# A change to a kernel

A Trainium2 kernel in raw Bass. Each change is traced through the code before it is run; then its result is given, and at the end why.

## The kernel

This version passes the check below. Parts that the changes do not touch are left out, as marked.

~~~python
import concourse.bass as bass
from concourse import mybir
from contextlib import ExitStack
def kernel_body(
    nc: bass.Bass,
    x: bass.AP,
    src: bass.AP,
    dst: bass.AP,
    edge_attr: bass.AP,
    edge_type: bass.AP,
    edge_weight: bass.AP,
    W1n: bass.AP,
# ... lines 13 to 27 left out
):
    f32 = mybir.dt.float32
    bf16 = mybir.dt.bfloat16
    i32 = mybir.dt.int32
# ... lines 32 to 34 left out
    P = 128
    N, F = x.shape
    E, DE = edge_attr.shape
    R, B = w_comp.shape
    H = W1n.shape[1]
    SLOPE, EPS = 0.1, 1e-5
    assert F == 64 and H == P and DE * 4 == P and B == 4 and 2 * F == P
# ... lines 42 to 44 left out
    assert NB == 2 * PAIRS and PAIRS % 2 == 1
    J = 4
    ST = P * J
# ... lines 48 to 53 stand in the diff
    TILES = FULL + 1
    V = 2
    HALF = BODY // V
    TURN = 2 * HALF
    LAST = FULL // V
    LOOPS = LAST // TURN
    assert LAST * V == FULL and LAST == LOOPS * TURN + HALF and BODIES == 2 * LOOPS + 1
    CH, REST = 5, 3
    CHUNKS = (NB - REST) // CH + 1
    assert CH * (CHUNKS - 1) + REST == NB and REST <= CH and CH * F <= 512
    EARLY = 3
    RC = FULL // P
# ... lines 66 to 74 stand in the diff
        def sb(name, shape, dt=f32):
            return ctx.enter_context(nc.sbuf_tensor(name, shape, dt))
        def pb(name, shape, dt=f32):
            return ctx.enter_context(nc.psum_tensor(name, shape, dt))
        def sem(name):
            return ctx.enter_context(nc.semaphore(name))
# ... lines 81 to 84 left out
        work_i = work[:, :].bitcast(i32)
        onehot_x = work[:, 0 : J * P].rearrange("p (j n) -> p j n", j=J)
        at_w = J * P
        msg = work[:, at_w : at_w + 2 * V * J * F].rearrange("p (r q f) -> p r q f", r=2, f=F)
        at_w += 2 * V * J * F
        onehot = work[:, at_w : at_w + 2 * V * J * P].rearrange("p (r q n) -> p r q n", r=2, n=P)
# ... lines 91 to 98 left out
        assert at_w + 2 * CH <= NB * F - P
        DST, SRC, TYPE, WEIGHT = range(4)
        RCH = RC + 2
        raw_lists = acc[:, 1, 0 : 4 * RCH * ST].rearrange("p (n c e) -> p n c e", n=4, c=RCH)
        int_lists = acc[:, 1, 0 : 3 * RCH * ST].bitcast(i32).rearrange("p (n c e) -> p n c e", n=3, c=RCH)
        src_turned = acc[:, 1, 4 * RCH * ST : 4 * RCH * ST + TILES * J].bitcast(i32).rearrange("p (t j) -> p t j", j=J)
        at_terms = 4 * RCH * ST + TILES * J
# ... lines 106 to 109 left out
        rows = sb("rows", [P, BODY, J, F])
        attr = sb("attr", [P, 2, HALF, V * J * DE])
        src_ix = sb("src_ix", [P, BODY, J], i32)
        rel = sb("rel", [P, TILES + 1, J])
# ... lines 114 to 119 stand in the diff
        hid = sb("hid", [P, 2, 2 * P])
        low_pair = low[:, :, :].rearrange("p k n -> p (k n)")
        hid_pair = hid[:, :, :].rearrange("p k n -> p (k n)")
        rel_pairs = rel[:, :, :].rearrange("p (q t) j -> p q (t j)", t=V)
        ident = sb("ident", [P, P])
# ... lines 125 to 137 left out
        W1e_d = sb("W1e_d", [P, 2, P])
# ... lines 139 to 157 left out
        base = sb("base", [P, TILES])
# ... lines 159 to 169 left out
        ps_T = pb("ps_T", [P, 512])
        ps_z = pb("ps_z", [P, 512])
# ... lines 172 to 175 left out
        ps_fin = pb("ps_fin", [P, 512])
# ... lines 177 to 200 left out
        list_taken = sem("list_taken")
# ... lines 202 to 224 left out
        node_out = sem("node_out")
        table_ready = sem("table_ready")
# ... lines 227 to 236 stand in the diff
        mm2_done = sem("mm2_done")
        msg_ready = [[sem(f"msg_ready{l}_{v}") for v in range(V)] for l in range(2)]
# ... lines 239 to 244 left out
        scattered = [[sem(f"scattered{l}_{v}") for v in range(V)] for l in range(2)]
        added = [[sem(f"added{l}_{v}") for v in range(V)] for l in range(2)]
# ... lines 247 to 262 left out
        def is_fixed(p):
            return isinstance(p, int)
# ... lines 265 to 270 left out
        def width(p):
            return 1 if is_fixed(p) and p == LAST else V
# ... lines 273 to 323 left out
        ZERO_FIRST, CAST_FIRST, PARTS_AT, REL_W_FIRST = 2, 27, 12, 17
# ... lines 325 to 330 left out
        NODE_STORES = PAIRS // 2 + 1
        TILE_GATHERS = 16 * J
        @block.sync
        def _(sp):
# ... lines 335 to 342 left out
            def load_list(n, a):
                o = raw_lists if n == WEIGHT else int_lists
                sp.dma_start(
                    o[:, n, 0:RC, :], a[0 : RC * P * ST].rearrange("(c p e) -> p c e", c=RC, p=P)
                ).then_inc(list_loaded[n], 16)
                sp.dma_start(
                    o[0:R_REST, n, RC, :], a[RC * P * ST : FULL * ST].rearrange("(p e) -> p e", e=ST)
                ).then_inc(list_loaded[n], 16)
                sp.dma_start(
# ... lines 352 to 358 stand in the diff
            rel_main = (CHUNKS - 1) * CH * P * R
            rel_chunks = rel_table[0:rel_main].rearrange("(c b p r) f -> c p b (r f)", b=CH, p=P, r=R)
            rel_last = rel_table[rel_main:].rearrange("(b p r) f -> p b (r f)", p=P, r=R)
            out_chunks = out[0 : (CHUNKS - 1) * CH * P, :].rearrange("(c b p) f -> c p b f", b=CH, p=P)
            def store_rel(c):
                parts = [(b, b + 1) for b in range(REST)] if is_fixed(c) else [(0, CH)]
                for lo, hi in parts:
                    sp.wait_ge(rel_staged, c * CH + hi)
                    sp.sem_inc(loads_begun, 1)
                    table = rel_last if is_fixed(c) else rel_chunks[c]
# ... lines 369 to 378 left out
                sp.dma_start(out_chunks[c], x_sb[:, bass.ds(c * CH, CH), :]).then_inc(s_out, 16)
            def layer0_loads():
# ... lines 381 to 393 stand in the diff
                sp.reg_mov(done, 0)
                with sp.Fori(0, BODIES - 1) as i:
                    sp.wait_ge(added[1][1], i * HALF + (HALF + ADD_LEAD[1]))
                    next_chunk(sp, done, limit, i + 1, store_out)
            for o, a in SCALE_CONSTS:
# ... lines 399 to 405 stand in the diff
                load_list(n, a)
            sp.wait_ge(s_b2e, 1)
            for q in range(V * J):
# ... lines 409 to 423 left out
        def _(pool):
            nc.gpsimd.memset(W1n_d[:], 0.0).then_inc(s_zero, 1)
            nc.gpsimd.memset(W1e_d[:], 0.0).then_inc(s_zero, 1)
            nc.gpsimd.memset(W2e_d[:], 0.0).then_inc(s_zero, 1)
            nc.gpsimd.memset(x_sb[:, NB - 1, :], 0.0).then_inc(s_zero, 1)
            nc.gpsimd.memset(ident[:], 0.0).then_inc(s_pool, 1)
            nc.gpsimd.iota(iota_i, pattern=[[1, P]], base=0, channel_multiplier=0).then_inc(s_pool, 1)
# ... lines 431 to 437 left out
            nc.gpsimd.memset(rel[:, FULL:, :], -1.0).then_inc(s_pads, 1)
            nc.gpsimd.memset(enorm[:, FULL:, :], 0.0).then_inc(s_pads, 1)
# ... lines 440 to 447 left out
            def cast(n, c):
                if c == 0:
                    pool.wait_ge(list_loaded[n], 16 * 3)
                rows_c, m = ((P, ST), (R_REST, ST), (1, TAIL_P * J))[max(0, c - RC + 1)]
                nc.gpsimd.tensor_copy(
                    raw_lists[0:rows_c, n, c, 0:m], int_lists[0:rows_c, n, c, 0:m]
                ).then_inc(dst_cast if n == DST else lists_cast, 1)
            for q in range(PAIRS):
                if q == 0:
                    pool.wait_ge(s_x_first, 16)
                if q == FIRST // 2:
                    pool.wait_ge(s_x, 16)
# ... lines 460 to 465 stand in the diff
                    cast((q - CAST_FIRST) // RCH, (q - CAST_FIRST) % RCH)
            def gather(l, t):
                table = (node_table, rel_table)[l]
                if l == 1:
                    lists = row_ix
# ... lines 471 to 483 stand in the diff
                    ).then_inc(gathered[l][t % BODY], 16)
            for l in range(2):
                ready, count = ((table_ready, 16 * NODE_STORES), (table2_ready, 16 * (CHUNKS - 1 + REST)))[l]
                pool.wait_ge(ready, count)
# ... lines 488 to 492 left out
        def _(act):
# ... lines 494 to 500 left out
            def node_copy(q, k):
                act.wait_ge(node_T, q + 1)
                nc.scalar.copy(node_xT[k], node_psT[k][:, 0:P]).then_inc(node_copied, 1)
# ... lines 504 to 512 left out
                    node_lower(i * 2 + k, k)
                    node_copy(i * 2 + (k + 2), k)
            node_lower(PAIRS - 3, 0)
# ... lines 516 to 537 stand in the diff
                    low_pair, ps_z[:, :], ACT.Identity, bias=b1e_low[:], scale=SLOPE
                ).then_inc(low_ready, 1)
# ... lines 540 to 552 stand in the diff
                    enorm[:, bass.ds(k * BODY, n), :].rearrange("p t j -> p (t j)"),
                ).then_inc(weights_staged, 1)
            copied, rooted, limit = (act.alloc_register(f"act_{n}") for n in ("copied", "rooted", "limit"))
            tabled = act.alloc_register("act_tabled")
            def root(count, n):
                act.wait_ge(var_ready, count)
                of_blocks = var[:, 0:n]
                nc.scalar.activation(of_blocks, of_blocks, ACT.Sqrt, bias=eps_c[:], scale=1.0 / F).then_inc(std_ready, 1)
            def copy_blocks(l, c, halves):
# ... lines 562 to 566 left out
                nc.scalar.copy(to_turn, acc[:, 0, bass.ds(c * (CH * P), CH * P)]).then_inc(block_copied[l], 1)
            def copy0(c, halves):
# ... lines 569 to 573 left out
                act.sem_inc(root_tables, 1)
# ... lines 575 to 584 left out
            def rel_copies(c, part=None):
                lo, hi = part or (0, blocks_in(c))
                if lo == 0:
                    n = blocks_in(c)
                    act.wait_ge(normed[0], c + 1)
                    nc.scalar.copy(x_sb[:, bass.ds(c * CH, n), :], fresh[:, 0:n, :]).then_inc(x_kept, 1)
                    act.wait_ge(table2_ready, c * 16)
                    act.sem_inc(copies_begun, 1)
                def turned(b):
                    act.wait_ge(x_turned, c * CH + (b + 1))
                    nc.scalar.copy(xT[:, b % 2, :], ps_xT[0:F, :]).then_inc(xT_ready, 1)
                turned(lo)
                for b in range(lo, hi):
                    if b + 1 < hi:
                        turned(b + 1)
                    act.wait_ge(rel_made, c * CH + (b + 1))
                    nc.scalar.copy(rel_rows[:, b, :], ps_rel[b % 2][:, :]).then_inc(rel_staged, 1)
# ... lines 602 to 606 left out
            for n, o in ((SRC, src_turned), (WEIGHT, enorm)):
                for c, bank in enumerate(list_banks):
                    act.wait_ge(list_turned, n * 4 + c + 1)
# ... lines 610 to 626 stand in the diff
                    if u == NORM_AFTER:
                        next_chunk(act, rooted, limit, k, roots0)
# ... lines 629 to 631 left out
            with act.Fori(0, LOOPS) as i:
                for h in range(2):
                    half_of_layer0(i * 2 + h, [i * TURN + (h * HALF + u) for u in range(HALF)])
                    next_chunk(act, copied, limit, i * 2 + (h + 1), lambda c: copy0(c, i * 2 + (h + 1)))
            first = LAST - HALF
            step(first)
            next_chunk(act, rooted, limit, BODIES - 1, roots0)
            step(first + 1)
            next_chunk(act, tabled, limit, BODIES - 1, rel_copies)
            step(first + 2)
# ... lines 642 to 647 left out
            act.wait_ge(msg_ready[0][0], LAST + 1 + MSG_LEAD)
# ... lines 649 to 651 left out
            def half_of_layer1(i, h):
                act.wait_ge(msg_ready[1][1], i * TURN + ((h + 1) * HALF + MSG_LEAD))
# ... lines 654 to 664 left out
        def _(dve):
            steps = [0]
            def link(ins):
                steps[0] += 1
                ins.then_inc(s_dve, 1)
                dve.wait_ge(s_dve, steps[0])
# ... lines 671 to 688 left out
            def take_part(t):
                link(nc.vector.tensor_copy(b2e_parts[:, t, :], (b2e_res if t else b2e_f)[:]))
                if t == 2:
                    dve.sem_inc(s_b2e, 1)
# ... lines 693 to 703 left out
            def rel_add(b):
                link(nc.vector.tensor_tensor(rel_w[:], rel_w[:], rel_terms, ALU.add))
                if b == B - 1:
                    dve.sem_inc(rel_w_ready, 1)
            def span(v, c):
                if v == 0 and c == 0:
                    dve.wait_ge(dst_cast, RCH)
                rows_c, m = ((P, ST), (R_REST, ST), (1, TAIL_P * J))[max(0, c - RC + 1)]
# ... lines 712 to 738 left out
            link(nc.vector.tensor_scalar(spans_i[:, :, 1], spans_i[:, :, 1], 7, None, ALU.logical_shift_right))
# ... lines 740 to 743 left out
            first_of, furthest = (bank[0:1, 0:FULL].rearrange("o (q t) -> o q t", t=V) for bank in ps_span)
            link(nc.vector.tensor_copy(base[:], ps_span[1][:, 0:TILES]))
            of_pairs = base[0:1, 0:FULL].rearrange("o (q t) -> o q t", t=V)
            nc.vector.tensor_tensor(control[:, 0:LAST, 0], of_pairs[:, :, 0], of_pairs[:, :, 1], ALU.add)
            nc.vector.tensor_copy(control[:, 0:LAST, 3], furthest[:, :, 0])
            nc.vector.tensor_copy(control[:, 0:LAST, 1:3], first_of)
            nc.vector.tensor_copy(control[:, LAST, 0:1], ps_span[1][0:1, FULL:TILES])
            nc.vector.tensor_copy(control[:, LAST, 3:4], ps_span[1][0:1, FULL:TILES])
            link(nc.vector.tensor_copy(control[:, LAST, 1:2], ps_span[0][0:1, FULL:TILES]))
            link(nc.vector.tensor_copy(base[:], ps_span[0][:, 0:TILES]))
            def relative(o, turned, t, n):
# ... lines 755 to 761 stand in the diff
            for c, bank in enumerate(list_banks):
                dve.wait_ge(list_turned, c + 1)
                n = min(P, FULL - c * P)
                turned = bank[:, :].rearrange("p (j t) -> p t j", j=J)
# ... lines 766 to 772 stand in the diff
            nc.vector.tensor_reduce(
                final_f[:, 0 : BODIES - 1], base[0:1, 0 : FULL - BODY].rearrange("o (i u) -> o i u", u=BODY),
                axis=AX.X, op=ALU.min)
            nc.vector.tensor_reduce(final_f[:, BODIES - 1 : BODIES], base[0:1, FULL - BODY : early], axis=AX.X, op=ALU.min)
            link(nc.vector.tensor_reduce(final_f[:, BODIES:], base[0:1, early:], axis=AX.X, op=ALU.min))
            step = 1
            while step < BODIES + 1:
                n = BODIES + 1 - step
                link(nc.vector.tensor_tensor(later_least[:, 0:n], final_f[:, 0:n], final_f[:, step:], ALU.min))
                link(nc.vector.tensor_copy(final_f[:, 0:n], later_least[:, 0:n]))
                step *= 2
            link(nc.vector.tensor_scalar(chunk_ends, iota_f[0:1, 0 : CHUNKS - 1], float(CH * P), float(CH * P), ALU.mult, ALU.add))
            link(nc.vector.tensor_tensor(
                is_below,
                final_f[:, 1:].rearrange("o (i c) -> o i c", c=1).to_broadcast([1, BODIES, CHUNKS - 1]),
                chunk_ends.rearrange("o (i c) -> o i c", i=1).to_broadcast([1, BODIES, CHUNKS - 1]),
                ALU.is_ge))
            link(nc.vector.tensor_reduce(later_least[:, 0:BODIES], is_below, axis=AX.X, op=ALU.add))
            link(nc.vector.memset(later_least[:, BODIES:], CHUNKS - 1))
            nc.vector.memset(final[:, 0:1], 0)
            link(nc.vector.tensor_copy(final[:, 1:], later_least[:, 0 : BODIES + 1]))
            dve.sem_inc(s_control, 1)
            def row_of(o, sources, types):
                return nc.vector.scalar_tensor_tensor(o, sources, float(R), types, ALU.mult, ALU.add)
# ... lines 797 to 809 stand in the diff
            x_done, shift, left, lead, landed, staged = (
                dve.alloc_register(f"dve_{n}") for n in ("x_done", "shift", "left", "lead", "landed", "staged")
            )
            def count(p, ahead, offset):
                return p + 1 + ahead + offset if is_fixed(p) else lead
            def span_of(p, r):
                dve.reg_load(
                    [further[r]] + window[r][0 : width(p)],
                    control[0:1, bass.ds(p, 1), 0 : 1 + width(p)].rearrange("p o v -> p (o v)"),
                )
            def one_hot(o, r, q):
                return nc.vector.tensor_tensor(
                    o,
                    iota_ps.rearrange("p (o n) -> p o n", o=1).to_broadcast([P, q, P]),
                    r.rearrange("p (j o) -> p j o", o=1).to_broadcast([P, q, P]),
                    ALU.is_equal,
                )
            def add_window(first, bank, at):
                for g in range(2):
                    f = slice(g * F, (g + 1) * F)
                    a = acc[f, 0, bass.ds(first, P)]
                    last = nc.vector.tensor_tensor(a, a, bank[f, at + g * P : at + (g + 1) * P], ALU.add)
# ... lines 832 to 834 left out
            def add_sums(l, p, u, v):
                dve.wait_ge(scattered[l][v], count(p, 0, SUM_LEAD))
# ... lines 837 to 862 left out
            def main_one_hot(p, r):
                q = width(p) * J
                of_pair = rel_pairs[:, bass.ds(p, 1), 0:q].rearrange("p o j -> p (o j)")
                one_hot(onehot[:, r, 0:q, :], of_pair, q)
            def edge_hidden(p):
                dve.wait_ge(low_ready, count(p, 0, 0))
# ... lines 869 to 874 stand in the diff
                    dve.wait_ge(gathered[l][slot], (p // HALF + 1) * TILE_GATHERS)
                else:
                    if slot == 0:
                        dve.reg_add(landed, landed, TILE_GATHERS)
                    dve.wait_ge(gathered[l][slot], landed)
                tile = rows[:, slot, :, :]
                if l == 0:
                    if v == 0:
                        dve.wait_ge(mm2_done, count(p, 0, MM2_LEAD))
                    factor = ps_o[u % 2][:, v * J * F : (v + 1) * J * F].rearrange("p (j f) -> p j f", f=F)
                else:
                    if slot == 0 and is_fixed(p):
                        dve.wait_ge(weights_staged, p // HALF + 1)
                    elif slot == 0:
                        dve.reg_add(staged, staged, 1)
                        dve.wait_ge(weights_staged, staged)
                    factor = ps_o[u // HALF % 2][:, slot * J : (slot + 1) * J].rearrange(
                        "p (j o) -> p j o", o=1).to_broadcast([P, J, F])
# ... lines 893 to 896 left out
            dve.sem_inc(mm2_done, MM2_LEAD)
            for l in range(2):
                for v in range(V):
                    dve.sem_inc(added[l][v], ADD_LEAD[v])
                    dve.sem_inc(scattered[l][v], SUM_LEAD)
                dve.sem_inc(fin_read[l], 1)
# ... lines 903 to 908 left out
            def in_chunk(c, l):
                taken = [0]
                def link_c(ins):
                    taken[0] += 1
                    ins.then_inc(chunk_steps, 1)
                    first = c * STEPS0 if l == 0 else c * STEPS1 + CHUNKS * STEPS0
                    dve.wait_ge(chunk_steps, first + taken[0])
                return link_c, taken
            def layer_norm(link_c, n, count, target, scaled=False, kept=None):
# ... lines 918 to 925 left out
                dve.wait_ge(std_ready, count)
                link_c(nc.vector.reciprocal(inv_std[:, 0:n], var[:, 0:n]))
                if kept is not None:
                    dve.wait_ge(x_turned, kept * CH)
                    dve.sem_inc(norms_begun, 1)
                    dve.wait_ge(x_kept, kept)
                    dve.sem_inc(norms_begun, 1)
                return nc.vector.tensor_tensor(target, apart, over_features(inv_std, n), ALU.mult)
            def finish0(c):
# ... lines 935 to 945 left out
                dve.sem_inc(fin_read[0], 1)
                dve.sem_inc(normed[0], 1)
            def finish1(c):
# ... lines 949 to 957 left out
                dve.sem_inc(fin_read[1], 1)
                dve.sem_inc(normed[1], 1)
                assert taken[0] == STEPS1, taken
            def last_step(l):
                dve.wait_ge(added[l][1], LAST + ADD_LEAD[1])
                add_sums(l, LAST, HALF, 0)
                dve.wait_ge(added[l][0], LAST + 1 + ADD_LEAD[0])
# ... lines 965 to 977 stand in the diff
                main_one_hot(q, n % 2)
                message(0, q, n, 0)
                add_sums(0, p, u, 1)
# ... lines 981 to 987 stand in the diff
                    dve.wait_ge(added[1][1], count(p, -1, ADD_LEAD[1]))
                main_one_hot(q, n % 2)
                message(1, q, n, 0)
                add_sums(1, p, u, 0)
                dve.wait_ge(added[1][0], count(p, 0, ADD_LEAD[0]))
                if width(q) == V:
                    message(1, q, n, 1)
                add_sums(1, p, u, 1)
# ... lines 996 to 1004 stand in the diff
            def layer(l, finish_chunk):
                dve.reg_mov(done, 0)
                dve.reg_mov(x_done, 0)
                dve.reg_mov(lead, 3)
                dve.reg_mov(landed, TILE_GATHERS)
# ... lines 1010 to 1012 left out
                message(l, 0, 0, 0)
                if l == 1:
# ... lines 1015 to 1023 stand in the diff
                        dve.sem_inc(half_done[l], 1)
# ... lines 1025 to 1034 stand in the diff
        def _(pe):
            pe.wait_ge(s_pool, 5)
            def node_transpose(q, k):
                pe.wait_ge(node_staged, q + 1)
                nc.tensor.transpose(node_psT[k][:, 0:P], x_pair[:, k, :], ident[:]).then_inc(node_T, 1)
            def node_first(q, k):
                pe.wait_ge(node_copied, q + 1)
                for b in range(2):
                    last = nc.tensor.matmul(
                        node_z[k][:, b * P : (b + 1) * P], W1n_d[:, b, :], node_xT[k], start=True, stop=True
                    )
                last.then_inc(node_mm1, 1)
            def node_second(q, k):
                pe.wait_ge(node_hid, q + 1)
                for b in range(2):
                    last = nc.tensor.matmul(
# ... lines 1051 to 1053 left out
                last.then_inc(node_mm2, 1)
# ... lines 1055 to 1065 left out
            node_first(PAIRS - 2, 1)
            node_second(PAIRS - 3, 0)
# ... lines 1068 to 1073 stand in the diff
                    rows_c = (P, R_REST, 1)[max(0, c - RC + 1)]
                    at = FULL if c == RCH - 1 else c * P
                    last = nc.tensor.matmul(
                        ps_span[v][:, at : at + rows_c],
                        spans[0:rows_c, c, v : v + 1].to_broadcast([rows_c, P]),
                        ident[0:rows_c, 0:rows_c], start=True, stop=True,
                    )
# ... lines 1081 to 1100 stand in the diff
                elif n != DST:
                    pe.wait_ge(lists_cast, RCH * n)
                for c in range(RC):
                    bank_free(n, c)
                    turn(n, c).then_inc(list_turned, 1)
                bank_free(n, RC)
                turn(n, RC)
                turn(n, RC + 1).then_inc(list_turned, 1)
# ... lines 1109 to 1127 stand in the diff
                w, bank = width(p), ps_o[u % 2]
                pe.wait_ge(hid_ready, count(p, HID_LEAD))
                nc.tensor.matmul(
                    bank[:, 0 : w * J * F], ones_3[:], b2e_3[:, 0 : w * J * F], start=True, stop=False,
                    skip_group_check=True,
                )
                for t in range(w):
                    for pr in range(2):
                        at, z = (t * 2 + pr) * P, (pr * V + t) * P
                        last = nc.tensor.matmul(
                            bank[:, at : at + P], hid_pair[:, z : z + P], W2e_d[:],
                            start=False, stop=(t == w - 1 and pr == 1), skip_group_check=True,
                        )
                last.then_inc(mm2_done, 1)
            def sum_by_target(data, hot, bank):
                for jj in range(2):
                    last = nc.tensor.matmul(
# ... lines 1145 to 1148 left out
            def scatter(l, p, r):
                pe.reg_load(further, control[0:1, bass.ds(p, 1), 0:1].rearrange("p o v -> p (o v)"))
                for t in range(width(p)):
                    pe.wait_ge(msg_ready[l][t], count(p, MSG_LEAD))
                    of_tile = slice(t * J, (t + 1) * J)
                    sum_by_target(msg[:, r, of_tile, :], onehot[:, r, of_tile, :], sums[l][r][t]).then_inc(
                        scattered[l][t], 1)
                with pe.While(lambda: pe.snap(further) > 0):
                    pe.reg_load(left, control[0:1, bass.ds(p, 1), 3:4].rearrange("p o v -> p (o v)"))
                    pe.reg_sub(further, further, left)
                    for t in range(width(p)):
# ... lines 1160 to 1169 left out
            def step0(p, u, i):
                scatter(0, p, u % 2)
                if not is_fixed(p) or p + 2 <= LAST:
# ... lines 1173 to 1180 stand in the diff
            def finish(l, c):
                pe.wait_ge(fin_read[l], c + 1)
                if isinstance(c, int):
                    pe.wait_ge(half_done[l], BODIES + 1)
                    pe.wait_ge(added[l][1], LAST + 1 + ADD_LEAD[1])
                else:
                    pe.wait_ge(block_copied[l], c + 1)
                for b in range(blocks_in(c)):
# ... lines 1189 to 1192 left out
                    nc.tensor.matmul(
                        ps_fin[:, b * F : (b + 1) * F], block, fold[:], start=True, stop=True,
# ... lines 1195 to 1199 left out
            def rel_products(c, pairs, part=None):
# ... lines 1201 to 1203 left out
                pe.sem_inc(products_begun, 1)
                def turned(b):
# ... lines 1206 to 1209 left out
                for b in range(lo, hi):
                    pe.wait_ge(xT_ready, c * CH + (b + 1))
                    if b + 1 < hi:
                        turned(b + 1)
# ... lines 1214 to 1219 left out
            def finish_whole0(c):
                finish0(c)
                rel_products(c, LAST + 1)
            for l in range(2):
                pe.sem_inc(block_turned[l], 1)
            pe.reg_mov(done, 0)
            pe.reg_mov(tabled, 0)
            pe.reg_mov(x_done, 0)
            pe.wait_ge(s_control, 1)
# ... lines 1229 to 1246 stand in the diff
                    if u in PART_AFTER:
                        part_of_chunk(
                            pe, tabled, limit, k, PART_AFTER.index(u), lambda c, part: rel_products(c, first + (u + 1), part))
            pe.reg_mov(lead, 4)
            with pe.Fori(0, LOOPS) as i:
                for h in range(2):
                    half0(i * 2 + h, h, i, i * TURN + h * HALF)
                    next_chunk(pe, done, limit, i * 2 + (h + 1), finish0)
            first = LAST - HALF
            step0(first, 0, LOOPS)
            step0(first + 1, 1, LOOPS)
            next_chunk(pe, tabled, limit, BODIES - 1, lambda c: rel_products(c, first + 2))
            step0(first + 2, 2, LOOPS)
            next_chunk(pe, done, limit, BODIES, finish0)
            step0(first + 3, 3, LOOPS)
# ... lines 1262 to 1297 left out
    for i, (shape, dtype) in enumerate(_OUTS):
# ... lines 1299 to 1304 left out
~~~

## The check

Each version is built for the chip and then run in the instruction-level simulator with its race detector on. The run must end, and the outputs must be finite and agree with the reference within bounds. A version can fail by a data race, a semaphore race, a deadlock, NaN or inf, wrong values, a read of memory that it has not written, or a refusal by the build. The simulator fills memory that was never written with NaN and refuses most reads of bytes that still belong to an earlier tile.

## Change 1, to the kernel above

~~~diff
--- before.py
+++ after.py
@@ -48,6 +48,10 @@
     FULL = E // ST
     TAIL_P = (E - FULL * ST) // J
     assert TAIL_P * J == E - FULL * ST and 0 < TAIL_P < P
+    TAIL_ROWS = [min(P, max(0, E - FULL * ST - j * P)) for j in range(J)]
+    TAIL_FULL = TAIL_ROWS.count(P)
+    TAIL_REST = TAIL_ROWS[TAIL_FULL]
+    assert TAIL_REST and not any(TAIL_ROWS[TAIL_FULL + 1 :]) and P == J * DE
     BODY = 10
     BODIES = FULL // BODY
     assert FULL == BODY * BODIES
@@ -66,9 +70,9 @@
     R_REST = FULL - RC * P
     node_table = nc.dram_tensor("node_table", (NB * P, F), f32, kind="Internal").ap()
     rel_table = nc.dram_tensor("rel_table", (NB * P * R, F), f32, kind="Internal").ap()
-    src_begin = src[0 : BODY * ST].rearrange("(s p j) -> p s j", p=P, j=J)
+    src_begin = src[0 : BODY * ST].rearrange("(s e) -> s e", e=ST)
     weight_flat = edge_weight.rearrange("e o -> (e o)")
-    attr_groups = edge_attr[0 : FULL * ST, :].rearrange("(g s p r) k -> g p s (r k)", s=HALF, p=P, r=V * J)
+    attr_groups = edge_attr[0 : FULL * ST, :].rearrange("(g s p j) k -> g p s (j k)", s=V * HALF, p=P, j=J)
     attr_rest = edge_attr[FULL * ST : E, :].rearrange("(p j) k -> p (j k)", j=J)
     ctx = ExitStack()
     with ctx:
@@ -114,6 +118,8 @@
         row_ix = sb("row_ix", [P, TILES, J], i32)
         enorm = sb("enorm", [P, TILES, J])
         x_pair = rows[:, 0, :, :].rearrange("p (k b) f -> p k (b f)", k=2)
+        first_i = rows[0:BODY, 4:6, :, :].rearrange("p t j f -> p (t j f)").bitcast(i32)
+        first_f = rows[0:BODY, 6:8, :, :].rearrange("p t j f -> p (t j f)")
         attrT = sb("attrT", [P, V * P])
         node_xT = [attrT[:, 0:P], rows[:, 1, 0:2, :].rearrange("p j f -> p (j f)")]
         low = sb("low", [P, 2, 2 * P])
@@ -227,10 +233,13 @@
         table2_ready = sem("table2_ready")
         s_out = sem("s_out")
         attr_loaded = [sem(f"attr_loaded{h}") for h in range(2)]
-        src_first = sem("src_first")
+        first_loaded = sem("first_loaded")
+        first_cast = sem("first_cast")
+        first_turned = sem("first_turned")
+        first_taken = sem("first_taken")
         gathered = [[sem(f"gathered{l}_{u}") for u in range(BODY)] for l in range(2)]
-        transposed = sem("transposed")
-        attr_copied = sem("attr_copied")
+        attr_turned = sem("attr_turned")
+        turns_begun = sem("turns_begun")
         mm1_done = sem("mm1_done")
         low_ready = sem("low_ready")
         hid_ready = sem("hid_ready")
@@ -352,7 +361,9 @@
                     o[0:1, n, RC + 1, 0 : TAIL_P * J], a[FULL * ST : E].rearrange("(o e) -> o e", o=1)
                 ).then_inc(list_loaded[n], 16)
             def load_attr(h, g):
-                sp.dma_start(attr[:, h, :, :], attr_groups[g]).then_inc(attr_loaded[h], 16)
+                sp.dma_start(
+                    attr[:, h, :, :].rearrange("p u (t q) -> p (u t) q", t=V), attr_groups[g]
+                ).then_inc(attr_loaded[h], 16)
             def load_attr_tail():
                 sp.dma_start(attr[0:TAIL_P, 1, 0, 0 : J * DE], attr_rest).then_inc(attr_loaded[1], 16)
             done, limit = (sp.alloc_register(f"sp_{n}") for n in ("done", "limit"))
@@ -381,13 +392,13 @@
                 sp.reg_mov(done, 0)
                 with sp.Fori(0, LOOPS - 1) as i:
                     for h in range(2):
-                        sp.wait_ge(transposed, i * TURN + (h + 1) * HALF)
+                        sp.wait_ge(attr_turned, i * TURN + (h + 1) * HALF)
                         load_attr(h, i * 2 + (2 + h))
                         next_chunk(sp, done, limit, i * 2 + h, store_rel)
-                sp.wait_ge(transposed, (BODIES - 2) * HALF)
+                sp.wait_ge(attr_turned, (BODIES - 2) * HALF)
                 load_attr(0, BODIES - 1)
                 next_chunk(sp, done, limit, BODIES - 3, store_rel)
-                sp.wait_ge(transposed, (BODIES - 1) * HALF)
+                sp.wait_ge(attr_turned, (BODIES - 1) * HALF)
                 load_attr_tail()
                 next_chunk(sp, done, limit, BODIES - 2, store_rel)
             def layer1_stores():
@@ -399,7 +410,7 @@
                 sp.dma_start(o, a).then_inc(s_scale_const, 16)
             for o, a in EDGE_CONSTS:
                 sp.dma_start(o, a).then_inc(s_edge_const, 16)
-            sp.dma_start(src_ix[:, :, :], src_begin).then_inc(src_first, 16)
+            sp.dma_start(first_i, src_begin).then_inc(first_loaded, 16)
             for h in range(2):
                 load_attr(h, h)
             for n, a in enumerate((dst, src, edge_type, weight_flat)):
@@ -460,6 +471,9 @@
                 if q == CUT // 2:
                     pool.wait_ge(s_x_rest, 16 * 2)
                 stage(q)
+                if q == CAST_FIRST - 1:
+                    pool.wait_ge(first_loaded, 16)
+                    nc.gpsimd.tensor_copy(first_f, first_i).then_inc(first_cast, 1)
                 if ZERO_FIRST <= q < ZERO_FIRST + ZERO_PARTS:
                     zero(q - ZERO_FIRST)
                 if CAST_FIRST <= q < CAST_FIRST + 3 * RCH:
@@ -471,13 +485,14 @@
                 else:
                     lists = src_ix if t < BODY else src_turned
                 if l == 0 and t == 0:
-                    pool.wait_ge(src_first, 16)
+                    pool.wait_ge(first_taken, 1)
                 if l == 0 and t == BODY:
-                    pool.wait_ge(list_taken, 5)
+                    pool.wait_ge(list_taken, 6)
                 if t >= BODY:
                     pool.wait_ge(msg_ready[l][t % V], (t - BODY) // V + 1 + MSG_LEAD)
-                n = P if t < FULL else TAIL_P
-                for j in range(J):
+                for j, n in enumerate(TAIL_ROWS if t == FULL else [P] * J):
+                    if n == 0:
+                        continue
                     nc.gpsimd.indirect_dma_start(
                         rows[0:n, t % BODY, j, :], None, table,
                         bass.IndirectOffsetOnAxis(ap=lists[0:n, t, j : j + 1], axis=0),
@@ -516,22 +531,16 @@
             node_copy(PAIRS - 1, 0)
             node_lower(PAIRS - 2, 1)
             node_lower(PAIRS - 1, 0)
+            act.wait_ge(first_turned, 1)
+            nc.scalar.copy(
+                src_ix[:, :, :], ps_fin[:, 0 : J * BODY].rearrange("p (j t) -> p t j", j=J)
+            ).then_inc(first_taken, 1)
             act.wait_ge(s_edge_const, 16 * len(EDGE_CONSTS))
             nc.scalar.mul(b1e_low[:], b1e_c[:], SLOPE).then_inc(s_setup, 1)
             act.wait_ge(s_setup, 2)
             lead = act.alloc_register("act_lead")
             def count(p):
                 return lead
-            def edge_copy(p):
-                w = width(p) * P
-                act.wait_ge(transposed, p + 1 if is_fixed(p) else count(p))
-                if width(p) == V:
-                    nc.scalar.copy(
-                        attrT[:, :].rearrange("k (t q c) -> k c t q", t=V, c=V),
-                        ps_T[:, 0:w].rearrange("k (c t q) -> k c t q", t=V, c=V),
-                    ).then_inc(attr_copied, 1)
-                else:
-                    nc.scalar.copy(attrT[:, 0:w], ps_T[:, 0:w]).then_inc(attr_copied, 1)
             def edge_lower(p):
                 act.wait_ge(mm1_done, p + 1 + MM1_LEAD if is_fixed(p) else count(p))
                 nc.scalar.activation(
@@ -540,13 +549,10 @@
             def step(p):
                 if not is_fixed(p):
                     edge_lower(p)
-                    edge_copy(p)
                     act.reg_add(lead, lead, 1)
                     return
                 if p + 2 <= LAST:
                     edge_lower(p + 2)
-                if p + 3 <= LAST:
-                    edge_copy(p + 3)
             def stage_weights(k, h, n):
                 nc.scalar.copy(
                     ps_o[h][:, 0 : n * J],
@@ -610,17 +616,15 @@
                     t = min(P, FULL - c * P)
                     turned = bank[:, :].rearrange("p (j t) -> p t j", j=J)
                     nc.scalar.copy(o[:, c * P : c * P + t, :], turned[:, 0:t, :]).then_inc(list_taken, 1)
-                nc.scalar.copy(o[0:TAIL_P, FULL, :], turned[0:TAIL_P, t, :]).then_inc(list_taken, 1)
+                for j, p in ((slice(0, TAIL_FULL), P), (slice(TAIL_FULL, TAIL_FULL + 1), TAIL_REST)):
+                    nc.scalar.copy(o[0:p, FULL, j], turned[0:p, t, j]).then_inc(list_taken, 1)
             act.reg_mov(tabled, 0)
             act.reg_mov(copied, 0)
             act.reg_mov(rooted, 0)
             act.wait_ge(s_control, 1)
             act.sem_inc(mm1_done, MM1_LEAD)
-            edge_copy(0)
             edge_lower(0)
-            edge_copy(1)
             edge_lower(1)
-            edge_copy(2)
             def half_of_layer0(k, pairs):
                 for u, p in enumerate(pairs):
                     step(p)
@@ -755,7 +759,7 @@
                 rows_p = o.shape[0]
                 return nc.vector.tensor_tensor(
                     o, turned,
-                    base[0:rows_p, t : t + n].rearrange("p (t o) -> p t o", o=1).to_broadcast([rows_p, n, J]),
+                    base[0:rows_p, t : t + n].rearrange("p (t o) -> p t o", o=1).to_broadcast([rows_p, n, o.shape[2]]),
                     ALU.subtract,
                 )
             dve.wait_ge(s_pads, 2)
@@ -766,7 +770,8 @@
                 link(relative(rel[:, c * P : c * P + n, :], turned[:, 0:n, :], c * P, n))
                 if n == P:
                     dve.sem_inc(rel_taken, 1)
-            link(relative(rel[0:TAIL_P, FULL : FULL + 1, :], turned[0:TAIL_P, n : n + 1, :], FULL, 1))
+            for j, p in ((slice(0, TAIL_FULL), P), (slice(TAIL_FULL, TAIL_FULL + 1), TAIL_REST)):
+                link(relative(rel[0:p, FULL : FULL + 1, j], turned[0:p, n : n + 1, j], FULL, 1))
             dve.sem_inc(rel_taken, 1)
             dve.wait_ge(table_ready, 16 * NODE_STORES)
             early = FULL - (HALF - EARLY) * V
@@ -797,13 +802,14 @@
             for c, bank in enumerate(list_banks):
                 dve.wait_ge(list_turned, TYPE * 4 + c + 1)
                 n = min(P, FULL - c * P)
-                dve.wait_ge(list_taken, c + 1 if n == P else 5)
+                dve.wait_ge(list_taken, c + 1 if n == P else 6)
                 tiles = slice(c * P, c * P + n)
                 turned = bank[:, :].rearrange("p (j t) -> p t j", j=J)
                 link(row_of(row_ix[:, tiles, :], src_turned[:, tiles, :], turned[:, 0:n, :]))
                 if n == P:
                     dve.sem_inc(row_taken, 1)
-            link(row_of(row_ix[0:TAIL_P, FULL, :], src_turned[0:TAIL_P, FULL, :], turned[0:TAIL_P, n, :]))
+            for j, p in ((slice(0, TAIL_FULL), P), (slice(TAIL_FULL, TAIL_FULL + 1), TAIL_REST)):
+                link(row_of(row_ix[0:p, FULL, j], src_turned[0:p, FULL, j], turned[0:p, n, j]))
             dve.sem_inc(row_taken, 1)
             window = [[dve.alloc_register(f"dve_window{r}{t}") for t in range(V)] for r in range(2)]
             further = [dve.alloc_register(f"dve_further{r}") for r in range(2)]
@@ -869,6 +875,11 @@
                 nc.vector.scalar_tensor_tensor(
                     hid_pair, ps_z[:, :], b1e_c[:], low_pair, ALU.add, ALU.max
                 ).then_inc(hid_ready, 1)
+            def attr_turn(p, u, turns):
+                if u % HALF == 0:
+                    dve.wait_ge(attr_loaded[u // HALF % 2], (turns + 1) * 16)
+                    dve.sem_inc(turns_begun, 1)
+                nc.vector.transpose(attrT[:, :], attr[:, u // HALF % 2, u % HALF, :]).then_inc(attr_turned, 1)
             def message(l, p, u, v):
                 slot = u % HALF * V + v
                 if is_fixed(p):
@@ -965,13 +976,15 @@
                 dve.sem_inc(added[l][1], 1)
                 extras(l, LAST, HALF % 2)
                 dve.sem_inc(half_done[l], 1)
-            def step0(p, u):
+            def step0(p, u, i):
                 q, n = p + 1, (u + 1) % TURN
                 if not is_fixed(p) or p + 2 <= LAST:
                     edge_hidden(p + 2)
                 if not is_fixed(p) or p > 0:
                     dve.wait_ge(added[0][1], count(p, -1, ADD_LEAD[1]))
                 message(0, p, u, 1)
+                if not is_fixed(p) or p + 3 <= LAST:
+                    attr_turn(p + 3, (u + 3) % TURN, i + (u + 3) // TURN)
                 add_sums(0, p, u, 0)
                 span_of(q, n % 2)
                 dve.wait_ge(added[0][0], count(p, 0, ADD_LEAD[0]))
@@ -981,7 +994,7 @@
                 extras(0, p, u % 2)
                 if not is_fixed(p):
                     dve.reg_add(lead, lead, 1)
-            def step1(p, u):
+            def step1(p, u, i):
                 q, n = p + 1, (u + 1) % TURN
                 span_of(q, n % 2)
                 if not is_fixed(p) or p > 0:
@@ -996,9 +1009,9 @@
                 extras(1, p, u % 2)
                 if not is_fixed(p):
                     dve.reg_add(lead, lead, 1)
-            def half(l, k, h, first, finish_chunk):
+            def half(l, k, h, i, first, finish_chunk):
                 for u in range(HALF):
-                    (step0, step1)[l](first + u, h * HALF + u)
+                    (step0, step1)[l](first + u, h * HALF + u, i)
                     if u == NORM_AFTER:
                         next_chunk(dve, done, limit, k, finish_chunk)
                 dve.sem_inc(half_done[l], 1)
@@ -1015,9 +1028,9 @@
                     message(l, 0, 0, 1)
                 with dve.Fori(0, LOOPS) as i:
                     for h in range(2):
-                        half(l, i * 2 + h, h, i * TURN + h * HALF, finish_chunk)
+                        half(l, i * 2 + h, h, i, i * TURN + h * HALF, finish_chunk)
                 for u in range(HALF):
-                    (step0, step1)[l](LAST - HALF + u, u)
+                    (step0, step1)[l](LAST - HALF + u, u, LOOPS)
                     if u == 0:
                         next_chunk(dve, done, limit, BODIES - 1, finish_chunk)
                     if u == EARLY - 1:
@@ -1025,10 +1038,13 @@
                         next_chunk(dve, done, limit, BODIES, finish_chunk)
                 last_step(l)
                 remaining_chunks(dve, done, limit, finish_chunk)
+            attr_turn(0, 0, 0)
             edge_hidden(0)
+            attr_turn(1, 1, 0)
             edge_hidden(1)
+            attr_turn(2, 2, 0)
             layer(0, finish0)
-            dve.wait_ge(list_taken, 10)
+            dve.wait_ge(list_taken, 12)
             dve.wait_ge(chunk_zeroed, CHUNKS)
             layer(1, finish1)
         @block.tensor
@@ -1068,6 +1084,11 @@
             node_first(PAIRS - 1, 0)
             node_second(PAIRS - 2, 1)
             node_second(PAIRS - 1, 0)
+            pe.wait_ge(first_cast, 1)
+            for j in range(J):
+                last = nc.tensor.transpose(
+                    ps_fin[:, j * BODY : (j + 1) * BODY], first_f[:, j * P : (j + 1) * P], ident[0:BODY, 0:BODY])
+            last.then_inc(first_turned, 1)
             pe.wait_ge(s_spans, 1)
             for v in range(2):
                 for c in range(RCH):
@@ -1081,20 +1102,23 @@
             last.then_inc(s_bcast, 1)
             def turn(n, c):
                 bank, rows_c = list_banks[min(c, RC)], (P, R_REST, 1)[max(0, c - RC + 1)]
-                m, at = (TAIL_P, R_REST) if c == RCH - 1 else (P, 0)
-                by_column = raw_lists[0:rows_c, n, c, :].rearrange("p (e j) -> p e j", j=J)
-                for j in range(J):
+                sizes, at = (TAIL_ROWS, R_REST) if c == RCH - 1 else ([P] * J, 0)
+                for j, m in enumerate(sizes):
+                    if m == 0:
+                        continue
                     last = nc.tensor.transpose(
-                        bank[0:m, j * P + at : j * P + at + rows_c], by_column[:, 0:m, j], ident[0:rows_c, 0:rows_c])
+                        bank[0:m, j * P + at : j * P + at + rows_c], raw_lists[0:rows_c, n, c, j * P : j * P + m],
+                        ident[0:rows_c, 0:rows_c])
                 return last
             def bank_free(n, c):
                 if n == SRC:
                     pe.wait_ge(rel_taken, c + 1)
                 elif n == TYPE:
-                    pe.wait_ge(list_taken, c + 1 if c < RC else 5)
+                    pe.wait_ge(list_taken, c + 1 if c < RC else 6)
                 elif n == WEIGHT:
                     pe.wait_ge(row_taken, c + 1)
             pe.wait_ge(node_out, PAIRS)
+            pe.wait_ge(first_taken, 1)
             for n in (DST, SRC, TYPE, WEIGHT):
                 if n == WEIGHT:
                     pe.wait_ge(list_loaded[WEIGHT], 16 * 3)
@@ -1109,19 +1133,13 @@
             further, left, x_done, lead = (pe.alloc_register(f"pe_{n}") for n in ("further", "left", "x_done", "lead"))
             def count(p, offset):
                 return p + 1 + offset if is_fixed(p) else lead
-            def attr_transpose(p, u, turns):
-                if u % HALF == 0:
-                    pe.wait_ge(attr_loaded[u // HALF % 2], (turns + 1) * 16)
-                for t in range(width(p)):
-                    last = nc.tensor.transpose(
-                        ps_T[:, t * P : (t + 1) * P], attr[:, u // HALF % 2, u % HALF, t * P : (t + 1) * P], ident[:])
-                last.then_inc(transposed, 1)
             def edge_first(p):
                 w = width(p) * P
-                pe.wait_ge(attr_copied, count(p, 0))
+                by_edge = attrT[:, 0:w].rearrange("k (t j q) -> k t q j", j=J, q=DE)
+                pe.wait_ge(attr_turned, count(p, 0))
                 for pr in range(2):
                     last = nc.tensor.matmul(
-                        ps_z[:, pr * V * P : pr * V * P + w], W1e_d[:, pr, :], attrT[:, 0:w], start=True, stop=True
+                        ps_z[:, pr * V * P : pr * V * P + w], W1e_d[:, pr, :], by_edge, start=True, stop=True
                     )
                 last.then_inc(mm1_done, 1)
             def edge_second(p, u):
@@ -1173,8 +1191,6 @@
                     edge_second(p + 2, u)
                 if not is_fixed(p) or p + 3 <= LAST:
                     edge_first(p + 3)
-                if not is_fixed(p) or p + 4 <= LAST:
-                    attr_transpose(p + 4, (u + 4) % TURN, i + (u + 4) // TURN)
                 if not is_fixed(p):
                     pe.reg_add(lead, lead, 1)
             done, limit, tabled = (pe.alloc_register(f"pe_{n}") for n in ("done", "limit", "tabled"))
@@ -1229,18 +1245,15 @@
             pe.wait_ge(rel_w_ready, 1)
             pe.wait_ge(s_b2e3, 16 * V * J)
             pe.wait_ge(s_edge_const, 16 * len(EDGE_CONSTS))
-            pe.wait_ge(list_taken, 10)
+            pe.wait_ge(list_taken, 12)
             pe.sem_inc(hid_ready, HID_LEAD)
             for l in range(2):
                 for v in range(V):
                     pe.sem_inc(msg_ready[l][v], MSG_LEAD)
-            attr_transpose(0, 0, 0)
             edge_first(0)
-            attr_transpose(1, 1, 0)
             for p in range(2):
                 edge_second(p, p)
                 edge_first(p + 1)
-                attr_transpose(p + 2, p + 2, 0)
             def half0(k, h, i, first):
                 for u in range(HALF):
                     step0(first + u, h * HALF + u, i)
~~~

### Trace

1. Hunks in diff order.
- TAIL_ROWS, TAIL_FULL and TAIL_REST split the tail over the J columns in runs of 128.
- `src_begin` becomes rows of 512 edges; `attr_groups` becomes one row group per tile.
- `first_i` and `first_f` alias `rows` slots 4:6 and 6:8 on 10 partitions.
- Semaphores: src_first, transposed and attr_copied go; first_loaded, first_cast, first_turned, first_taken, attr_turned and turns_begun come.
- SP: `load_attr` has a new shape, its waits move to attr_turned, and `first_i` is loaded.
- Pool: the cast to `first_f`; gathers run over TAIL_ROWS and skip n == 0.
- ACT: `src_ix` is copied from ps_fin; edge_copy is removed; there are two tail copies per list.
- DVE: tail work is split in two; `attr_turn` writes attrT; step0 and half take `i`.
- PE: `first_f` transposes into ps_fin, new `turn`, edge_first reads a permuted attrT, attr_transpose is removed. list_taken totals go from 5/10 to 6/12.

2. Edge order. Tile edge e = 4p + j sits at partition p, columns j*32..j*32+31. With p = 32a + q, the Trainium skill says a VectorE transpose gives independently transposed 32×32 blocks. So attrT[32a+k, t*128+32j+q] holds feature k of edge 128a+4q+j. `rearrange("k (t j q) -> k t q j")` streams column 4q+j, so the edge becomes row e%128, column group a = e//128. The lists are now turned from `raw_lists[..., j * P : j * P + m]`, which is the same order. `first_f[:, j * P : (j + 1) * P]` into ps_fin columns j*10.. agrees, and ACT reads it as `p (j t) -> p t j`. The orders match.

3. Is attrT overwritten while PE reads it? DVE step p runs `edge_hidden(p + 2)` and then `attr_turn(p + 3)`. edge_hidden waits on low_ready p+3, from ACT's edge_lower, which waits on mm1_done of edge_first(p+2), the last reader. The prologue alternates attr_turn and edge_hidden the same way. PE's `pe.wait_ge(attr_turned, count(p, 0))` has lead 4 at p = 0, where edge_first(3) needs 4 turns. Ordered.

4. Node-phase use of attrT as node_xT[0]: DVE reaches attr_turn(0) after waits on list_turned, which PE raises after all node_first matmuls. Closed.

5. attr reload. SP waits on attr_turned i*10+(h+1)*5, the end of group 2i+h, before overwriting that half. At LAST, u = 5, so half 1, with wait (LOOPS+1)*16; half 1 gets LOOPS loads plus the tail. For p = LAST-5, u = 10%10 = 0, turns = LOOPS, and half 0 has LOOPS+1 loads. The tail load waits on (BODIES-1)*HALF, the end of the last half-1 group. Counts close.

6. Does the DVE/PE exchange cycle? DVE step p-1 issues message v=1, then attr_turn(p+2). PE step p-1 scatters p-1 (messages ready by then), then edge_second(p+1), then edge_first(p+2). DVE step p waits on that last one. No cycle.

7. First sources. DMA to first_i, Pool cast, PE transpose, ACT copy, first_taken, Pool gather t = 0. Gathers into slots 4..7 come after all readers. Whether ps_fin aliases a node or span bank stands in left-out lines; PE waits on first_taken only before the lists. Not decidable here.

8. list_taken. SRC gives 4 bank copies plus 2 tail copies = 6, and WEIGHT brings 12. The old 5 = 4+1 fixes RC at 3, so FULL lies from 385 to 511. Waits of 6 and 12 agree.

9. Gather counts at the tail. TILE_GATHERS = `16 * J` = 64. The loop now reads `for j, n in enumerate(TAIL_ROWS if t == FULL else [P] * J)` with `if n == 0: continue`. Only an issued gather does `.then_inc(gathered[l][t % BODY], 16)`. Does the tile still give 64? It does only if the tail exceeds 384 edges.

10. What tail does the code allow? FULL is 10 times an odd BODIES: 390, 410, 430, 450, 470, 490 or 510. The value of E is not printed. E = 200000 fits every assertion: FULL 390, BODIES 39, LOOPS 19, LAST 195 = 190+5, tail 320, TAIL_P 80. NB must be 3 mod 5 and twice an odd number; 98 fits (N = 12500, sixteen edges per node). TAIL_ROWS is then [128, 128, 64, 0], TAIL_FULL 2, TAIL_REST 64. The explicit zero skip and the assertion on later zeros also point to a zero column.

11. Follow it. Slot 0 receives t = 0, 10, ..., 380: 39*64 = 2496. Tile 390 adds 3*16 = 48, total 2544. The last loose step runs `message(0, q, n, 0)` with q = LAST, n = 5, slot = 5%5*2+0 = 0. Being fixed, it executes `dve.wait_ge(gathered[l][slot], (p // HALF + 1) * TILE_GATHERS)` = 40*64 = 2560. 2544 never reaches 2560.

12. Could something supply the missing 16? After the gather's then_inc the Pool code goes straight to `for l in range(2):`, so nothing follows the skip. The printed sem_incs raise mm2_done, added, scattered and fin_read, none of them gathered, and the diff adds none. Layer 1 uses separate semaphores. Before the change all four gathers ran with n = TAIL_P, giving exactly 64. So DVE stops at LAST in layer 0. PE waits on msg_ready[0][0], and SP and Pool follow.

13. Remaining tail work. `turn` skips m = 0; the relative, row_of and ACT tail copies cover columns 0:2 on 128 rows and column 2 on 64 rows. Column 3 keeps rel -1 and enorm 0 from the memsets, so its stale rows add nothing. Stale attr rows in the tail tile are finite.

14. Weighing. Orders, attrT reuse and attr reloads close. ps_fin aliasing is only a possible hazard on unseen lines. The missing gather increments stop the run on every schedule once the tail has 384 edges or fewer, which the most natural size gives. The forecast is a hang at the last pair's message in layer 0; the remaining doubt is the unprinted E.

Verdict before the run: it deadlocks (chance of passing: 12 in 100).

### Result

The version deadlocked.

~~~text
DeadlockException: Deadlock detected!
simulate(): machine quiescent with 13 timeline(s) still parked — deadlock:
  The program has branches, so an instruction said to be still to come may never run.
  Core 0: DVE is stuck at I-14665 (EventSemaphore, just before kernel.py:904): gathered0_0 (Sem151) is 2544 and must be >= 2560. Everything found on this core that adds to it has run; PL I-5595 (DMACopy, kernel.py:496) is the last in program order.
  Core 0: ACT is stuck at I-11368 (EventSemaphore, just before kernel.py:582): block_turned0 (Sem214) is 96 and must be >= 99. PE I-19207 (Matmult, kernel.py:1209) would add 1, but comes 21 instructions after I-19169, where PE is stuck; 7 more instructions would add to it.
  Core 0: PE is stuck at I-19169 (Matmult, kernel.py:1162): msg_ready0_0 (Sem177) is 198 and must be >= 199. DVE I-14666 (TensorTensor, kernel.py:904) would add 1, but comes 1 instruction after I-14665, where DVE is stuck.
  Core 0: PL is stuck at I-5597 (EventSemaphore, just before kernel.py:496): table2_ready (Sem143) is 304 and must be >= 352. SP I-290 (DMACopy, kernel.py:380) would add 16, but comes 1 instruction after I-289, where SP is stuck; 2 more instructions would add to it.
  Core 0: SP is stuck at I-289 (EventSemaphore, just before kernel.py:380): rel_staged (Sem124) is 95 and must be >= 96. ACT I-11383 (TensorCopy, kernel.py:607) would add 1, but comes 8 instructions after I-11368, where ACT is stuck; 2 more instructions would add to it.
~~~

## Trying a fix

Steps 9 to 12 found this: `gathered0_0` ends at 2544, DVE needs 2560, and `if n == 0: continue` leaves the other 16 unissued. The repair has the tail's wait count only issued gathers; layer 1 shares that line, so one edit mends both.

~~~diff
--- before.py
+++ after.py
@@ -884,5 +884,6 @@
                 slot = u % HALF * V + v
                 if is_fixed(p):
-                    dve.wait_ge(gathered[l][slot], (p // HALF + 1) * TILE_GATHERS)
+                    skipped = TAIL_ROWS.count(0) if p == LAST else 0
+                    dve.wait_ge(gathered[l][slot], (p // HALF + 1) * TILE_GATHERS - 16 * skipped)
                 else:
                     if slot == 0:
~~~

At LAST the wait becomes 2560 - 16 = 2544, which is every increment the slot receives, so it still covers all three tail gathers. Other pairs keep their counts. Column 3 reads older finite rows, which rel -1 keeps out of the sums. The remaining risk is a second fault behind the stop: layer 1, the tail's edge order or an unprinted wait on gathered. Layer 0 reached its last message without a reported race, which favours a pass. Chance of passing: 86 in 100.

The patched version passed the check.

The patched version passed; it was not run on a chip. This cures the fault: at LAST the wait asks for every increment the issued gathers give, in both layers, and no ordering is added or lost. Nothing of the change is given up. The run tests both layers together, so layer 1's need for the edit was not shown alone.

## Why change 1 failed

The deciding rule comes from the kernel's code: a wait for at least a count ends only if the increments issued reach that count. The Trainium skill's DMA page gives 16 as the full count of one DMA's completion, so each skipped gather takes 16 off the tile's total. Before the change the tail issued all J gathers, each on TAIL_P rows, and the constant TILE_GATHERS held for every tile. A chip would hang too (not run): nothing there supplies the missing 16.

The trace in hindsight. The trace's forecast was right, for the right cause; steps 9 to 12 decided it. Step 10 rested on a guess, "E = 200000 fits every assertion". The result bears out FULL = 390 and a three-column tail, and the awaited 352 = 16 * (CHUNKS - 1 + REST) gives CHUNKS = 20, NB = 98; E itself stays unprinted. One side statement in step 12 is false: "The printed sem_incs raise mm2_done, added, scattered and fin_read" omits others, such as half_done, normed and msg_ready; none raises gathered, so the finding holds. Step 7 left ps_fin aliasing open on omitted lines; the patched version keeps those transposes and passes, so the check does not object to them.

To carry over. When a change lets a loop skip some of a tile's DMAs, recount the semaphore total at every wait that counts them, above all in the last trip, where a constant per-tile count no longer holds.
